# A change to a kernel

A Trainium2 kernel in Tile for eight cores. Each change is traced through the code before it is run; then its result is given, and at the end why.

## The inputs

From the reference program:

~~~python
kernel_name = 'mk_audio_tower_d1_tok_audfeat512_r4_936d05'
~~~

The reference program's inputs, by name, type and shape, before any split over the cores:

~~~text
x: bfloat16 [64, 32, 250]
L0_tok_W_ve: bfloat16 [128, 32]
L0_tok_b_ve: bfloat16 [128]
L0_tok_W_lin: bfloat16 [128, 128]
L0_tok_b_lin: bfloat16 [128]
L0_attn_w_qkv: bfloat16 [384, 128]
L0_attn_w_out: bfloat16 [128, 128]
L0_attn_b_out: bfloat16 [128]
L0_ffn_attn_w: bfloat16 [128, 1]
L0_ffn_attn_b: bfloat16 [1]
L0_ffn_gate_w: bfloat16 [128, 8]
L0_ffn_gate_b: bfloat16 [8]
L0_ffn_w1: bfloat16 [8, 128, 512]
L0_ffn_b1: bfloat16 [8, 512]
L0_ffn_w2: bfloat16 [8, 512, 128]
L0_ffn_b2: bfloat16 [8, 128]
~~~

## The kernel

This version passes the check below.

~~~python
import math
from contextlib import ExitStack
import numpy as np
import ml_dtypes
import concourse.bass as bass
import concourse.tile as tile
from concourse import mybir
from concourse.libnrt import (
    PhysicalAddress,
    get_dma_mask_from_physical,
    logical_to_physical_core_id,
)
F32 = mybir.dt.float32
BF = mybir.dt.bfloat16
U32 = mybir.dt.uint32
ACTF = mybir.ActivationFunctionType
ALU = mybir.AluOpType
AX = mybir.AxisListType
T = 250
HT = 125
D = 128
NB = 8
NH = 8
NE = 8
ALPHA = 0.1
DECAY = -math.log(0.9)
EPS = 1e-5
def input_shard_spec():
    return {"x": (("core_a", "core_b", "hbm"), None, None)}
def _smoothing():
    a = np.zeros((T, T))
    a[0, 0] = 1.0
    for t in range(1, T):
        a[t] = (1 - ALPHA) * a[t - 1]
        a[t, t] += ALPHA
    m = 0.5 * (a + a[::-1, ::-1])
    d = np.zeros((T, T))
    for t in range(1, T):
        d[t, t] = 1.0
        d[t, t - 1] = -1.0
    return m @ d
def _consts():
    p = np.arange(128)
    eye = np.eye(128)
    cen = eye - 1.0 / 128
    mdt = _smoothing().T
    md = np.zeros((128, 2, T))
    md[:HT] = mdt.reshape(2, HT, T).transpose(1, 0, 2)
    diag = np.zeros((128, HT))
    k = np.arange(HT)
    diag[:HT] = np.exp(DECAY * np.maximum(k[:, None] - k[None, :], 0))
    q = np.arange(T)
    fq = np.zeros((128, T))
    fk = np.zeros((128, T))
    for j in range(4):
        r = 32 * j + 16
        fq[r] = 1.0
        fk[r] = np.where(q < HT, -q, 0)
        fq[r + 1] = (q >= HT)
        fk[r + 1] = np.where(q >= HT, -q, 0)
        fq[r + 2] = np.where(q < HT, -q, 0)
        fk[r + 2] = (q >= HT)
        fk[r + 3] = 1.0
    row0 = np.zeros((128, T))
    row0[0] = 1.0
    oc = np.full((128, 2), 1.0 / 128)
    dadd = np.zeros((128, HT))
    dadd[:HT] = np.maximum(k[:, None] - k[None, :], 0)
    a = np.concatenate([eye, cen, md.reshape(128, 2 * T)], axis=1)
    b = np.concatenate([diag, p[:, None], fq, fk, row0, oc, dadd], axis=1)
    return a.astype(ml_dtypes.bfloat16), b.astype(ml_dtypes.bfloat16)
def kernel(tc, ins, outs):
    nc = tc.nc
    PE, DVE, ACT, POOL, SP = nc.tensor, nc.vector, nc.scalar, nc.gpsimd, nc.sync
    out = outs[0]
    ca_np, cb_np = _consts()
    ca_d = nc.inline_tensor(ca_np, name="const_a")
    cb_d = nc.inline_tensor(cb_np, name="const_b")
    with ExitStack() as st:
        cp = st.enter_context(tc.sbuf_pool(name="consts", bufs=1))
        wk = st.enter_context(tc.sbuf_pool(name="work", bufs=2))
        ps_sc = st.enter_context(tc.psum_pool(name="ps_sc", bufs=2))
        ps_o = st.enter_context(tc.psum_pool(name="ps_o", bufs=1))
        ps_m = st.enter_context(tc.psum_pool(name="ps_m", bufs=3))
        def mt(shape, dt, name):
            return ps_m.tile(shape, dt, name=name, tag="m")
        nc.scalar.preload_act_table_set("exp_and_others")
        x_sb = cp.tile([128, 2, T], BF, name="x_sb")
        SP.dma_start(out=x_sb[:], in_=ins["x"][:, :, :].rearrange("(g b) c t -> (b c) g t", g=2))
        ca = cp.tile([128, 256 + 2 * T], BF, name="ca")
        ACT.dma_start(out=ca[:], in_=ca_d[:, :])
        ident = ca[:, 0:128]
        cen = ca[:, 128:256]
        mdt = ca[:, 256:].rearrange("p (c t) -> p c t", c=2)
        wlin = cp.tile([128, 128], BF, name="wlin")
        ACT.dma_start(out=wlin[:], in_=ins["L0_tok_W_lin"][:, :])
        wve = cp.tile([128, 32], BF, name="wve")
        ACT.dma_start(out=wve[:], in_=ins["L0_tok_W_ve"][:, :])
        wqkv = cp.tile([128, 3, 128], BF, name="wqkv")
        SP.dma_start(out=wqkv[:], in_=ins["L0_attn_w_qkv"][:, :].rearrange("(i o) h -> o i h", i=3))
        cb = cp.tile([128, 126 + 3 * T + 2 + HT], BF, name="cb")
        SP.dma_start(out=cb[:], in_=cb_d[:, :])
        ediag = cb[0:HT, 0:HT]
        fq = cb[:, 126:126 + T]
        fk = cb[:, 126 + T:126 + 2 * T]
        row0 = cb[:, 126 + 2 * T:126 + 3 * T]
        dadd = cb[0:HT, 126 + 3 * T + 2:]
        onec = cb[:, 126 + 3 * T:126 + 3 * T + 1]
        bcol = cp.tile([128, 3], BF, name="bcol")
        for i, nm in enumerate(["L0_tok_b_ve", "L0_tok_b_lin", "L0_attn_b_out"]):
            SP.dma_start(out=bcol[:, i:i + 1], in_=ins[nm][:].rearrange("(p o) -> p o", o=1))
        wout = cp.tile([128, 128], BF, name="wout")
        SP.dma_start(out=wout[:], in_=ins["L0_attn_w_out"][:, :])
        aw = cp.tile([128, 1], BF, name="aw")
        SP.dma_start(out=aw[:], in_=ins["L0_ffn_attn_w"][:, :])
        gw_b = cp.tile([128, NE], BF, name="gw_b")
        SP.dma_start(out=gw_b[:], in_=ins["L0_ffn_gate_w"][:, :])
        gb_b = cp.tile([128, NE], BF, name="gb_b")
        SP.dma_start(
            out=gb_b[:],
            in_=ins["L0_ffn_gate_b"][:].rearrange("(o e) -> o e", o=1).to_broadcast([128, NE]),
        )
        w2p = cp.tile([128, 4, 256], BF, name="w2p")
        POOL.memset(w2p[:], 0.0)
        wq_p = cp.tile([128, 8, 32], BF, name="wq_p")
        POOL.memset(wq_p[:], 0.0)
        wk_p = cp.tile([128, 8, 32], BF, name="wk_p")
        POOL.memset(wk_p[:], 0.0)
        brow = cp.tile([128, 128], BF, name="brow")
        POOL.memset(brow[:], 0.0)
        NQ = 3
        qpads, vaugs = [], []
        for i in range(NQ):
            qp = cp.tile([128, 2, 4, T], BF, name=f"qpad{i}")
            POOL.memset(qp[:], 0.0)
            qpads.append(qp)
            va = cp.tile([HT, 2, NH, 17], BF, name=f"vaug{i}")
            DVE.memset(va[:], 1.0)
            vaugs.append(va)
        mhalf = cp.tile([HT, 4], F32, name="mhalf")
        DVE.memset(mhalf[:], -0.5)
        b1p = cp.tile([128, 512], BF, name="b1p")
        DVE.memset(b1p[:], 0.0)
        b2p = cp.tile([128, 128], BF, name="b2p")
        DVE.memset(b2p[:], 0.0)
        POOL.dma_start(out=b1p[0:NE, :], in_=ins["L0_ffn_b1"][:, :])
        POOL.dma_start(out=b2p[0:NE, :], in_=ins["L0_ffn_b2"][:, :])
        NH_BUF = 3
        hbufs = []
        for i in range(NH_BUF):
            hb = cp.tile([128, 4, 256], BF, name=f"hbuf{i}")
            POOL.memset(hb[:, :, T:256], 0.0)
            hbufs.append(hb)
        w1s = [cp.tile([128, 512], BF, name=f"w1s{i}") for i in range(2 * NB)]
        w2s = [cp.tile([128, 4, 128], BF, name=f"w2s{i}") for i in range(2 * NB)]
        xT_ps = mt([HT, 2, 2, 128], BF, "xT_ps")
        for g in range(2):
            for c in range(2):
                PE.transpose(xT_ps[:, c, g, :], x_sb[:, g, c * HT:(c + 1) * HT], ident)
        xT = cp.tile([HT, 2, 2, 128], BF, name="xT")
        ACT.copy(xT[:], xT_ps[:])
        wl_ps = mt([128, 256], F32, "wl_ps")
        PE.matmul(wl_ps[:], lhsT=wlin[:], rhs=ca[:, 0:256], start=True, stop=True)
        wl = cp.tile([128, 256], BF, name="wl")
        DVE.tensor_copy(wl[:], wl_ps[:])
        wve4 = cp.tile([128, 4, 32], BF, name="wve4")
        DVE.tensor_copy(wve4[:], wve[:].unsqueeze(1).to_broadcast([128, 4, 32]))
        xs_ps = mt([128, 2, T], F32, "xs_ps")
        for g in range(2):
            for c in range(2):
                PE.matmul(
                    xs_ps[:, g, :], lhsT=xT[:, c, g, :], rhs=mdt[0:HT, c, :],
                    start=(g == 0 and c == 0), stop=(c == 1), skip_group_check=True,
                )
        xs = cp.tile([128, 2, T], BF, name="xs")
        ACT.copy(xs[:], xs_ps[:])
        w2_ps = mt([128, 256], F32, "w2_ps")
        PE.matmul(w2_ps[:], lhsT=wve4[:].rearrange("p a b -> p (a b)"), rhs=wl[:], start=True, stop=True)
        for s in range(4):
            DVE.tensor_copy(w2p[32 * s:32 * s + 32, s, :], w2_ps[32 * s:32 * s + 32, :])
        bt_ps = mt([128, 4], F32, "bt_ps")
        PE.matmul(bt_ps[:, 0:1], lhsT=wl[:, 0:128], rhs=bcol[:, 0:1], start=True, stop=False, skip_group_check=True)
        PE.matmul(bt_ps[:, 0:1], lhsT=ident, rhs=bcol[:, 1:2], start=False, stop=True, skip_group_check=True)
        PE.matmul(bt_ps[:, 1:2], lhsT=wl[:, 0:128], rhs=bcol[:, 0:1], start=False, stop=False, skip_group_check=True)
        PE.matmul(bt_ps[:, 1:2], lhsT=ident, rhs=bcol[:, 1:2], start=False, stop=False, skip_group_check=True)
        PE.matmul(bt_ps[:, 1:2], lhsT=ident, rhs=bcol[:, 2:3], start=False, stop=True, skip_group_check=True)
        btok = cp.tile([128, 2], BF, name="btok")
        DVE.tensor_copy(btok[:], bt_ps[:, 0:2])
        bc_ps = mt([128, 2], F32, "bc_ps")
        PE.matmul(bc_ps[:], lhsT=cen, rhs=btok[:], start=True, stop=True)
        bc = cp.tile([128, 2], F32, name="bc")
        DVE.tensor_copy(bc[:], bc_ps[:])
        fqb = cp.tile([128, NB, T], BF, name="fqb")
        def prep_qkv():
            for i, dst in enumerate([wq_p, wk_p]):
                t_ps = mt([128, 128], F32, "wt_ps")
                PE.matmul(t_ps[:], lhsT=wqkv[:, i, :], rhs=ident, start=True, stop=True)
                DVE.tensor_copy(dst[:, :, 0:16], t_ps[:].rearrange("p (h d) -> p h d", h=8))
            t_ps = mt([128, 128], F32, "wt_ps")
            PE.matmul(t_ps[:], lhsT=wqkv[:, 2, :], rhs=ident, start=True, stop=True)
            DVE.tensor_copy(wv[:], t_ps[:])
            DVE.tensor_copy(fqb[:], fq.unsqueeze(1).to_broadcast([128, NB, T]))
        def prep_rest():
            wo_ps = mt([128, 256], F32, "wo_ps")
            PE.matmul(wo_ps[:], lhsT=wout[:], rhs=ca[:, 0:256], start=True, stop=True)
            DVE.tensor_copy(wo[:], wo_ps[:])
            br_ps = mt([1, 128], F32, "br_ps")
            PE.matmul(br_ps[:], lhsT=btok[:, 1:2], rhs=ident, start=True, stop=True)
            DVE.tensor_copy(brow[0:1, :], br_ps[:])
            DVE.tensor_copy(awb[:], aw[:].to_broadcast([128, 128]))
            DVE.tensor_copy(gaw[:, 0:NE], gw_b[:])
            DVE.tensor_copy(gaw[:, NE:NE + 1], aw[:])
            DVE.tensor_copy(gb[:], gb_b[:])
            DVE.tensor_copy(iota[:], cb[:, 125:126])
        wv = cp.tile([128, 128], BF, name="wv")
        wo = cp.tile([128, 256], BF, name="wo")
        awb = cp.tile([128, 128], BF, name="awb")
        gaw = cp.tile([128, NE + 1], BF, name="gaw")
        gb = cp.tile([128, NE], F32, name="gb")
        iota = cp.tile([128, 1], F32, name="iota")
        def layernorm(src_ps, bias_col, dst, sq_eng):
            hc = wk.tile([128, 2, T], BF, name="hc", tag="hc", bufs=3)
            ACT.activation(hc[:], src_ps[:, :, :], ACTF.Identity, bias=bias_col)
            yield 1
            sq = wk.tile([128, 2, T], BF, name="sq", tag="sq")
            sq_eng.tensor_tensor(out=sq[:], in0=hc[:], in1=hc[:], op=ALU.mult)
            yield 2
            var_ps = mt([HT, 4], F32, "var_ps")
            for i in range(2):
                for c in range(2):
                    PE.matmul(
                        var_ps[:, 2 * i + c:2 * i + c + 1], lhsT=sq[:, i, c * HT:(c + 1) * HT],
                        rhs=onec, start=(i == 0 and c == 0), stop=True, skip_group_check=True,
                    )
            yield 1
            var = wk.tile([HT, 4], F32, name="var", tag="var")
            DVE.tensor_scalar(out=var[:], in0=var_ps[:], scalar1=EPS, scalar2=None, op0=ALU.add)
            rs = wk.tile([HT, 4], BF, name="rs", tag="rs")
            POOL.tensor_tensor(out=rs[:], in0=var[:], in1=mhalf[:], op=ALU.pow)
            yield 2
            rb_ps = mt([128, 2, T], F32, "rb_ps")
            for i in range(2):
                for c in range(2):
                    PE.matmul(
                        rb_ps[:, i, c * HT:(c + 1) * HT],
                        lhsT=rs[:, 2 * i + c:2 * i + c + 1].to_broadcast([HT, 128]),
                        rhs=ident[0:HT, 0:HT], start=(i == 0 and c == 0), stop=True, skip_group_check=True,
                    )
            yield 1
            DVE.tensor_tensor(out=dst[:], in0=hc[:], in1=rb_ps[:, :, :], op=ALU.mult)
        n1 = [cp.tile([128, 2, T], BF, name=f"n1_{p}") for p in range(NB // 2)]
        n2 = [cp.tile([128, 2, T], BF, name=f"n2_{p}") for p in range(NB // 2)]
        attnT = [cp.tile([128, T], BF, name=f"attnT{b}") for b in range(NB)]
        oh = cp.tile([128, NB, 2], BF, name="oh")
        b1c = cp.tile([128, 4, NB], F32, name="b1c")
        gts = cp.tile([128, NB, 2], F32, name="gts")
        idx = cp.tile([128, NB, 8], U32, name="idx")
        def stage_ln1(p):
            h_ps = mt([128, 2, T], F32, "h_ps")
            for i in range(2):
                b = 2 * p + i
                PE.matmul(
                    h_ps[:, i, :], lhsT=w2p[:, b % 4, 128:256], rhs=xs[:, b // 4, :],
                    start=(i == 0), stop=True, skip_group_check=True,
                )
            yield 1
            yield from layernorm(h_ps, bc[:, 0:1], n1[p], DVE if p < 2 else POOL)
        qkv = {}
        def stage_qkv(b):
            nT = n1[b // 2][:, b % 2, :]
            q_ps = mt([128, 2, T], F32, "q_ps")
            for g in range(2):
                PE.matmul(
                    q_ps[:, g, :], lhsT=wq_p[:, 4 * g:4 * g + 4, :].rearrange("p a b -> p (a b)"), rhs=nT,
                    start=(g == 0), stop=True, skip_group_check=True,
                )
            yield 1
            q_sb = wk.tile([128, 2, T], BF, name="q_sb", tag="q_sb")
            DVE.scalar_tensor_tensor(
                out=q_sb[:], in0=q_ps[:], scalar=1.0 / (4.0 * DECAY),
                in1=fqb[:, b, :].unsqueeze(1).to_broadcast([128, 2, T]), op0=ALU.mult, op1=ALU.add,
            )
            qp = qpads[b % NQ]
            for j in range(4):
                if b == 0 and j % 2:
                    ACT.copy(qp[32 * j:32 * j + 32, :, j, :], q_sb[32 * j:32 * j + 32, :, :])
                else:
                    POOL.tensor_copy(qp[32 * j:32 * j + 32, :, j, :], q_sb[32 * j:32 * j + 32, :, :])
            k_ps = mt([128, 2, T], F32, "k_ps")
            for g in range(2):
                PE.matmul(
                    k_ps[:, g, :], lhsT=wk_p[:, 4 * g:4 * g + 4, :].rearrange("p a b -> p (a b)"), rhs=nT,
                    start=(g == 0), stop=True, skip_group_check=True,
                )
            yield 1
            k_sb = wk.tile([128, 2, T], BF, name="k_sb", tag="k_sb", bufs=3)
            DVE.tensor_tensor(
                out=k_sb[:], in0=k_ps[:], in1=fk.unsqueeze(1).to_broadcast([128, 2, T]), op=ALU.add
            )
            va = vaugs[b % NQ]
            qkv[b] = (qp, k_sb, va)
            v_ps = mt([HT, 2, 128], F32, "v_ps")
            for c in range(2):
                PE.matmul(
                    v_ps[:, c, :], lhsT=nT[:, c * HT:(c + 1) * HT], rhs=wv[:],
                    start=(c == 0), stop=True, skip_group_check=True,
                )
            yield 1
            DVE.tensor_copy(va[:, :, :, 0:16], v_ps[:].rearrange("p c (h d) -> p c h d", h=8))
        tiles = {}
        outs_ps = {}
        def score(t):
            b, c, g = t // 4, t // 2 % 2, t % 2
            qp, k_sb, _ = qkv[b]
            sc = ps_sc.tile([128, 2, 512], F32, name="sc", tag="sc")
            for jj in range(2):
                PE.matmul(
                    sc[0:HT, jj, 0:500], lhsT=k_sb[:, g, c * HT:(c + 1) * HT],
                    rhs=qp[:, g, 2 * jj:2 * jj + 2, :].rearrange("p a t -> p (a t)"),
                    start=True, stop=not diag_on_pe(t), skip_group_check=True,
                )
            if diag_on_pe(t):
                for jj in range(2):
                    PE.matmul(
                        sc[0:HT, jj, 0:500].rearrange("p (a t) -> p a t", a=2)[:, :, c * HT:(c + 1) * HT],
                        lhsT=ident[0:HT, 0:HT], rhs=dadd.unsqueeze(1).to_broadcast([HT, 2, HT]),
                        start=False, stop=True, skip_group_check=True,
                    )
            tiles[t] = sc
        def diag_on_pe(t):
            return t // 2 % 2 == 1
        def expo(t):
            sc = tiles[t]
            pt = wk.tile([HT, 4, T], BF, name="pt", tag="pt", bufs=5)
            ACT.activation(
                pt[:].rearrange("p (a j) t -> p a (j t)", a=2), sc[0:HT, :, 0:500], ACTF.Exp, scale=DECAY
            )
            tiles[t] = pt
        def diag(t):
            if diag_on_pe(t):
                return
            c = t // 2 % 2
            pt = tiles[t]
            DVE.tensor_tensor(
                out=pt[:, :, c * HT:(c + 1) * HT], in0=pt[:, :, c * HT:(c + 1) * HT],
                in1=ediag.unsqueeze(1).to_broadcast([HT, 4, HT]), op=ALU.mult,
            )
        def pv(t):
            b, c, g = t // 4, t // 2 % 2, t % 2
            va = qkv[b][2]
            if t % 4 == 0:
                outs_ps[b] = ps_o.tile([128, 2, NH, 17], F32, name="po", tag="po")
            po, pt = outs_ps[b], tiles.pop(t)
            for j in range(4):
                h = 4 * g + j
                for qc in range(2):
                    PE.matmul(
                        po[:, qc, h, :], lhsT=pt[:, j, 122 * qc:122 * qc + 128], rhs=va[:, c, h, :],
                        start=(c == 0 and g == 0 and j == 0 and qc == 0), stop=(c == 1),
                        skip_group_check=True,
                    )
        def attn_out(b):
            po = outs_ps.pop(b)
            rec = wk.tile([128, 2, NH], F32, name="rec", tag="rec")
            DVE.reciprocal(rec[:], po[:, :, :, 16])
            a_sb = wk.tile([128, 2, NH, 16], BF, name="a_sb", tag="a_sb")
            DVE.tensor_tensor(
                out=a_sb[:], in0=po[:, :, :, 0:16], in1=rec[:].unsqueeze(3).to_broadcast([128, 2, NH, 16]),
                op=ALU.mult,
            )
            yield 1
            at_ps = mt([128, 2, 128], BF, "at_ps")
            for qc in range(2):
                PE.transpose(at_ps[:, qc, :], a_sb[:, qc].rearrange("p h d -> p (h d)"), ident)
            yield 1
            DVE.tensor_copy(attnT[b][:, 0:HT], at_ps[:, 0, 0:HT])
            DVE.tensor_copy(attnT[b][:, HT:T], at_ps[:, 1, 3:128])
        def stage_post(p):
            r_ps = mt([128, 2, T], F32, "r_ps")
            for i in range(2):
                b = 2 * p + i
                PE.matmul(r_ps[:, i, :], lhsT=w2p[:, b % 4, 128:256], rhs=xs[:, b // 4, :],
                          start=(i == 0), stop=False, skip_group_check=True)
                PE.matmul(r_ps[:, i, :], lhsT=wo[:, 128:256], rhs=attnT[b][:],
                          start=False, stop=True, skip_group_check=True)
            yield 1
            yield from layernorm(r_ps, bc[:, 1:2], n2[p], POOL)
            yield 1
            s_ps = mt([128, 2, T], F32, "s_ps")
            PE.matmul(s_ps[:].rearrange("p a t -> p (a t)"), lhsT=awb[:],
                      rhs=n2[p][:].rearrange("p a t -> p (a t)"), start=True, stop=True)
            gs_ps = mt([HT, 2, 2, 9], F32, "gs_ps")
            for i in range(2):
                for c in range(2):
                    PE.matmul(gs_ps[:, i, c, :], lhsT=n2[p][:, i, c * HT:(c + 1) * HT], rhs=gaw[:],
                              start=(i == 0 and c == 0), stop=True, skip_group_check=True)
            yield 1
            mx_s = wk.tile([128, 2], F32, name="mx_s", tag="mx_s")
            DVE.tensor_reduce(out=mx_s[:], in_=s_ps[:], axis=AX.X, op=ALU.max)
            g_sb = wk.tile([HT, 2, 2, 9], F32, name="g_sb", tag="g_sb")
            DVE.tensor_copy(g_sb[:], gs_ps[:])
            sd = wk.tile([HT, 2, 2], F32, name="sd", tag="sd")
            DVE.tensor_tensor(out=sd[:], in0=g_sb[:, :, :, 8], in1=mx_s[0:HT, :].unsqueeze(2).to_broadcast([HT, 2, 2]),
                              op=ALU.subtract)
            DVE.memset(g_sb[:, :, :, 8], 1.0)
            yield 1
            th = half_tanh(sd[:].rearrange("p i c -> p (i c)"), HT, 4)
            yield 1
            e = wk.tile([HT, 4], F32, name="e", tag="e")
            exp_of_tanh(e[:], th, HT, 4)
            yield 1
            lg_ps = mt([128, 2, 9], F32, "lg_ps")
            for i in range(2):
                for c in range(2):
                    PE.matmul(lg_ps[:, i, :], lhsT=e[:, 2 * i + c:2 * i + c + 1].to_broadcast([HT, 128]),
                              rhs=g_sb[:, i, c, :], start=(i == 0 and c == 0), stop=(c == 1), skip_group_check=True)
            yield 1
            n, b0 = 2, 2 * p
            rse = wk.tile([128, 2, 1], F32, name="rse", tag="rse")
            DVE.reciprocal(rse[:], lg_ps[:, :, 8:9])
            lg = wk.tile([128, n, NE], F32, name="lg", tag="lg")
            for i in range(2):
                DVE.scalar_tensor_tensor(out=lg[:, i, :], in0=lg_ps[:, i, 0:8], scalar=rse[:, i, :], in1=gb[:],
                                         op0=ALU.mult, op1=ALU.add)
            mx = wk.tile([128, n, 8], F32, name="mx", tag=f"mx{n}")
            bs = [b0, b0 + 1]
            for i, b in enumerate(bs):
                DVE.max(mx[:, i, :], lg[:, i, :])
            for i, b in enumerate(bs):
                DVE.max_index(idx[:, b, :], mx[:, i, :], lg[:, i, :])
                for k in range(2):
                    ex_id = SP.value_load(idx[0:1, b, k:k + 1], min_val=0, max_val=NE - 1)
                    SP.dma_start(
                        out=w1s[2 * b + k][:],
                        in_=ins["L0_ffn_w1"][bass.ds(ex_id, 1), :, :].rearrange("e d h -> d (e h)"),
                    )
                    SP.dma_start(
                        out=w2s[2 * b + k][:],
                        in_=ins["L0_ffn_w2"][bass.ds(ex_id, 1), :, :].rearrange("e (p c) o -> p (e c) o", c=4),
                    )
            df = wk.tile([128, n * 8], F32, name="df", tag=f"df{n}")
            DVE.tensor_tensor(out=df[:].rearrange("p (a e) -> p a e", a=n), in0=mx[:],
                              in1=mx[:, :, 0:1].to_broadcast([128, n, 8]), op=ALU.subtract)
            idf = wk.tile([128, n, 2], F32, name="idf", tag=f"idf{n}")
            DVE.tensor_copy(idf[:], idx[:, b0:b0 + n, 0:2])
            DVE.tensor_scalar(out=oh[:, b0:b0 + n, :], in0=idf[:], scalar1=iota[:], scalar2=None, op0=ALU.is_equal)
            yield 1
            th = half_tanh(df[:], 128, n * 8)
            bs_ps = mt([128, 4, n], F32, "bs_ps")
            for c in range(4):
                PE.matmul(bs_ps[:, c, :], lhsT=b1p[:, c::4], rhs=oh[:, b0:b0 + n, 1],
                          start=(c == 0), stop=True, skip_group_check=True)
            yield 1
            DVE.tensor_copy(b1c[:, :, b0:b0 + n], bs_ps[:])
            ex = wk.tile([128, n, 8], F32, name="ex", tag=f"ex{n}")
            exp_of_tanh(ex[:].rearrange("p a e -> p (a e)"), th, 128, n * 8)
            z = wk.tile([128, n], F32, name="z", tag=f"z{n}")
            DVE.tensor_reduce(out=z[:], in_=ex[:], axis=AX.X, op=ALU.add)
            z2 = wk.tile([128, n], F32, name="z2", tag=f"z2{n}")
            DVE.tensor_tensor(out=z2[:], in0=ex[:, :, 0], in1=ex[:, :, 1], op=ALU.add)
            z3 = wk.tile([128, n], F32, name="z3", tag=f"z3{n}")
            DVE.scalar_tensor_tensor(out=z3[:], in0=z[:], scalar=1e-9, in1=z2[:], op0=ALU.mult, op1=ALU.add)
            rz = wk.tile([128, n], F32, name="rz", tag=f"rz{n}")
            DVE.reciprocal(rz[:], z3[:])
            DVE.tensor_tensor(out=gts[:, b0:b0 + n, :], in0=ex[:, :, 0:2],
                              in1=rz[:].unsqueeze(2).to_broadcast([128, n, 2]), op=ALU.mult)
        def half_tanh(src, m, n):
            th = wk.tile([m, n], F32, name="th", tag=f"th{n}")
            ACT.activation(th[:], src, ACTF.Tanh, scale=0.5)
            return th
        def exp_of_tanh(dst, th, m, n):
            den = wk.tile([m, n], F32, name="den", tag=f"den{n}")
            DVE.tensor_scalar(out=den[:], in0=th[:], scalar1=-1.0, scalar2=1.0, op0=ALU.mult, op1=ALU.add)
            rden = wk.tile([m, n], F32, name="rden", tag=f"rden{n}")
            DVE.reciprocal(rden[:], den[:])
            DVE.scalar_tensor_tensor(out=dst, in0=th[:], scalar=1.0, in1=rden[:], op0=ALU.add, op1=ALU.mult)
        def ffn_hidden(b, k):
            nT = n2[b // 2][:, b % 2, :]
            w1k = w1s[2 * b + k]
            h_ps = ps_sc.tile([128, 2, 512], F32, name="h_ps", tag="sc")
            for c in range(4):
                o = h_ps[:, c // 2, (c % 2) * T:(c % 2) * T + T]
                PE.matmul(o, lhsT=w1k[:, c::4], rhs=nT, start=(c % 2 == 0), stop=(k == 1), skip_group_check=True)
                if k == 0:
                    PE.matmul(o, lhsT=b1p[:, c::4], rhs=oh[:, b, 0:1].to_broadcast([128, T]),
                              start=False, stop=True, skip_group_check=True)
            return h_ps
        def ffn_gelu(b, k, h_ps):
            h_sb = hbufs[(2 * b + k) % NH_BUF]
            if k == 0:
                ACT.activation(
                    h_sb[:, :, 0:T].rearrange("p (a j) t -> p a j t", a=2),
                    h_ps[:, :, 0:500].rearrange("p a (j t) -> p a j t", j=2), ACTF.Gelu,
                )
            else:
                for c in range(4):
                    ACT.activation(h_sb[:, c, 0:T], h_ps[:, c // 2, (c % 2) * T:(c % 2) * T + T], ACTF.Gelu,
                                   bias=b1c[:, c, b:b + 1])
            return h_sb
        def ffn_out(b, k, h_sb, y_ps):
            for j in range(2):
                for c in range(4):
                    PE.matmul(
                        y_ps[:, k, j, :], lhsT=h_sb[:, c, j::2], rhs=w2s[2 * b + k][:, c, :],
                        start=(k == 0 and c == 0 and j == 0), stop=False, skip_group_check=True,
                    )
                PE.matmul(y_ps[:, k, j, :], lhsT=oh[:, b, k:k + 1].to_broadcast([128, 128]), rhs=b2p[:],
                          start=False, stop=True, skip_group_check=True)
        def ffn_residual(b):
            r_ps = mt([HT, 2, 128], F32, "r1_ps")
            for j in range(2):
                PE.matmul(r_ps[:, j, :], lhsT=xs[:, b // 4, j::2], rhs=w2p[:, b % 4, 0:128],
                          start=(j == 0), stop=False, skip_group_check=True)
                PE.matmul(r_ps[:, j, :], lhsT=attnT[b][:, j::2], rhs=wo[:, 0:128],
                          start=False, stop=False, skip_group_check=True)
                PE.matmul(r_ps[:, j, :], lhsT=row0[:, 0:HT], rhs=brow[:],
                          start=False, stop=True, skip_group_check=True)
            return r_ps
        def ffn_gelu_out(y_ps):
            eo = wk.tile([HT, 2, 256], BF, name="eo", tag="eo")
            ACT.activation(eo[:], y_ps[0:HT].rearrange("p k j o -> p k (j o)"), ACTF.Gelu)
            return eo
        def ffn_combine(b, eo, r_ps):
            acc = wk.tile([HT, 256], F32, name="acc", tag="acc")
            DVE.scalar_tensor_tensor(
                out=acc[:], in0=eo[:, 0, :], scalar=gts[0:HT, b, 0:1], in1=r_ps[:].rearrange("p j o -> p (j o)"),
                op0=ALU.mult, op1=ALU.add,
            )
            r = round_of(b)
            DVE.scalar_tensor_tensor(
                out=o_sb[r][:, b - R0[r], :], in0=eo[:, 1, :], scalar=gts[0:HT, b, 1:2], in1=acc[:],
                op0=ALU.mult, op1=ALU.add,
            )
        RN = [2, 2, 2, 1, 1]
        R0 = [sum(RN[:r]) for r in range(len(RN))]
        o_sb = [cp.tile([HT, n, 256], BF, name=f"o_sb{r}") for r, n in enumerate(RN)]
        gath = [cp.tile([HT, 8, n, 256], BF, name=f"gath{r}") for r, n in enumerate(RN)]
        out_v = out[:, :, :].rearrange("(r b) (p j) o -> p r b (j o)", r=8, j=2)
        def round_of(b):
            return max(r for r in range(len(RN)) if R0[r] <= b)
        with tc.collective(
            replica_groups=[list(range(8))], shared_outs=[g[:] for g in gath], sems=len(RN)
        ) as cc:
            E = mybir.EngineType
            with tc.manual_schedule(engines={E.Activation, E.PE, E.DVE, E.Pool}):
                side = []
                def start(gen, delay=0):
                    side.append([delay, gen])
                def tick():
                    for task in list(side):
                        task[0] -= 1
                        if task[0] <= 0:
                            try:
                                task[0] = next(task[1])
                            except StopIteration:
                                side.remove(task)
                def drain(gen):
                    for _ in gen:
                        pass
                ln0, ln1 = stage_ln1(0), stage_ln1(1)
                next(ln0)
                next(ln0)
                next(ln0)
                prep_qkv()
                next(ln0)
                next(ln1)
                next(ln1)
                prep_rest()
                next(ln0)
                next(ln1)
                next(ln0)
                next(ln1)
                drain(ln0)
                drain(stage_qkv(0))
                start(ln1)
                NT = 4 * NB
                POST_AT = {8 * p + 12: p for p in range(NB // 2)}
                score(0)
                t = 0
                while t < NT + 2:
                    if t == 0:
                        start(stage_qkv(1))
                    if t in (0, 8):
                        start(stage_ln1(2 if t == 0 else 3))
                    if t % 4 == 3 and t // 4 + 2 < NB:
                        start(stage_qkv(t // 4 + 2))
                    if t + 1 < NT:
                        score(t + 1)
                    if t < NT:
                        expo(t)
                    if t >= 5 and (t - 5) % 4 == 0:
                        start(attn_out((t - 5) // 4))
                    if t in POST_AT:
                        p = POST_AT[t]
                        start(stage_post(p))
                    if 0 <= t - 1 < NT:
                        diag(t - 1)
                    if 0 <= t - 2 < NT:
                        pv(t - 2)
                    tick()
                    t += 1
                units = [(b, k) for b in range(NB) for k in range(2)]
                ys, hps, hsb, eos, res = {}, {}, {}, {}, {}
                for u in range(len(units) + 4):
                    if u == 1:
                        start(stage_post(3))
                    if u < len(units):
                        hps[u] = ffn_hidden(*units[u])
                    if 0 <= u - 1 < len(units):
                        hsb[u - 1] = ffn_gelu(*units[u - 1], hps.pop(u - 1))
                    if u >= 4 and u % 2 == 0 and (u - 4) // 2 < NB:
                        b = (u - 4) // 2
                        eos[b] = ffn_gelu_out(ys.pop(b))
                        res[b] = ffn_residual(b)
                    if 0 <= u - 2 < len(units):
                        b, k = units[u - 2]
                        if k == 0:
                            ys[b] = mt([128, 2, 2, 128], F32, "y_ps")
                        ffn_out(b, k, hsb.pop(u - 2), ys[b])
                    for _ in range(3):
                        tick()
                    if u >= 4 and u % 2 == 0 and (u - 4) // 2 < NB:
                        b = (u - 4) // 2
                        ffn_combine(b, eos.pop(b), res.pop(b))
                        finish_batch(tc, cc, b, RN, R0, o_sb, gath, out_v)
def finish_batch(tc, cc, b, RN, R0, o_sb, gath, out_v):
    for r, n in enumerate(RN):
        if b == R0[r] + n - 1:
            send(tc, cc, r, R0[r], n, o_sb, gath, out_v)
def send(tc, cc, r, b0, n, o_sb, gath, out_v):
    nc = tc.nc
    for arm in tc.SwitchCoreId([mybir.EngineType.Pool, mybir.EngineType.SP], n=256):
        rank = arm.logical % 8
        base = arm.logical - rank
        par = arm.node_id_4 & 1
        phys0 = logical_to_physical_core_id(base, par, trn_type="TRN2")
        if rank == 0:
            total = sum(
                bin(get_dma_mask_from_physical(logical_to_physical_core_id(base + k, par, trn_type="TRN2"), phys0)).count("1")
                for k in range(1, 8)
            )
            nc.sync.dma_start(out=out_v[:, 0, b0:b0 + n, :], in_=o_sb[r][:])
            if r == 0:
                cc.wait_entry_barrier(synchronizes=[g[:] for g in gath])
            cc.wait_inc(cc.sems[r], total, acquire=[gath[r][:]])
            for i in range(n):
                nc.sync.dma_start(out=out_v[:, 1:8, b0 + i, :], in_=gath[r][:, 1:8, i, :])
        else:
            me = int(arm) % 128
            pa = PhysicalAddress.from_phys(phys0)
            cc.remote_dma(
                gath[r][:, rank], o_sb[r][:], remote_sem=cc.sems[r], pid=pa.pnc, routing_id=pa.rid,
                dma_engine_mask=get_dma_mask_from_physical(me, phys0),
            )
~~~

## The check

Each version is built for the chip and then run in the instruction-level simulator with its race detector on. The run must end, and the outputs must be finite and agree with the reference within bounds. A version can fail by a data race, a semaphore race, a deadlock, NaN or inf, wrong values, a read of memory that it has not written, or a refusal by the build. The simulator fills memory that was never written with NaN and refuses most reads of bytes that still belong to an earlier tile. Tile gives a tile its slot at its first write; tiles of one tag take their slots in the order in which the code first writes them, while other ready work may be reordered; a deadlock over slots is found when the kernel is built.

## Change 1, to the kernel above

~~~diff
--- before.py
+++ after.py
@@ -25,6 +25,7 @@
 ALPHA = 0.1
 DECAY = -math.log(0.9)
 EPS = 1e-5
+LIMIT = 64.0
 def input_shard_spec():
     return {"x": (("core_a", "core_b", "hbm"), None, None)}
 def _smoothing():
@@ -66,8 +67,9 @@
     oc = np.full((128, 2), 1.0 / 128)
     dadd = np.zeros((128, HT))
     dadd[:HT] = np.maximum(k[:, None] - k[None, :], 0)
+    bm = (p[:, None] // 32 == p[None, :] // 32).astype(float)
     a = np.concatenate([eye, cen, md.reshape(128, 2 * T)], axis=1)
-    b = np.concatenate([diag, p[:, None], fq, fk, row0, oc, dadd], axis=1)
+    b = np.concatenate([diag, p[:, None], fq, fk, row0, oc, dadd, np.zeros((128, 1)), bm], axis=1)
     return a.astype(ml_dtypes.bfloat16), b.astype(ml_dtypes.bfloat16)
 def kernel(tc, ins, outs):
     nc = tc.nc
@@ -98,13 +100,14 @@
         ACT.dma_start(out=wve[:], in_=ins["L0_tok_W_ve"][:, :])
         wqkv = cp.tile([128, 3, 128], BF, name="wqkv")
         SP.dma_start(out=wqkv[:], in_=ins["L0_attn_w_qkv"][:, :].rearrange("(i o) h -> o i h", i=3))
-        cb = cp.tile([128, 126 + 3 * T + 2 + HT], BF, name="cb")
+        cb = cp.tile([128, 126 + 3 * T + 2 + HT + 1 + 128], BF, name="cb")
         SP.dma_start(out=cb[:], in_=cb_d[:, :])
         ediag = cb[0:HT, 0:HT]
         fq = cb[:, 126:126 + T]
         fk = cb[:, 126 + T:126 + 2 * T]
         row0 = cb[:, 126 + 2 * T:126 + 3 * T]
-        dadd = cb[0:HT, 126 + 3 * T + 2:]
+        dadd = cb[0:HT, 126 + 3 * T + 2:126 + 3 * T + 2 + HT]
+        bmask = cb[:, 126 + 3 * T + 3 + HT:]
         onec = cb[:, 126 + 3 * T:126 + 3 * T + 1]
         bcol = cp.tile([128, 3], BF, name="bcol")
         for i, nm in enumerate(["L0_tok_b_ve", "L0_tok_b_lin", "L0_attn_b_out"]):
@@ -190,7 +193,7 @@
         PE.matmul(bc_ps[:], lhsT=cen, rhs=btok[:], start=True, stop=True)
         bc = cp.tile([128, 2], F32, name="bc")
         DVE.tensor_copy(bc[:], bc_ps[:])
-        fqb = cp.tile([128, NB, T], BF, name="fqb")
+        fqb = cp.tile([128, NB, 2, T], BF, name="fqb")
         def prep_qkv():
             for i, dst in enumerate([wq_p, wk_p]):
                 t_ps = mt([128, 128], F32, "wt_ps")
@@ -199,7 +202,7 @@
             t_ps = mt([128, 128], F32, "wt_ps")
             PE.matmul(t_ps[:], lhsT=wqkv[:, 2, :], rhs=ident, start=True, stop=True)
             DVE.tensor_copy(wv[:], t_ps[:])
-            DVE.tensor_copy(fqb[:], fq.unsqueeze(1).to_broadcast([128, NB, T]))
+            DVE.tensor_copy(fqb[:].rearrange("p b g t -> p (b g) t"), fq.unsqueeze(1).to_broadcast([128, 2 * NB, T]))
         def prep_rest():
             wo_ps = mt([128, 256], F32, "wo_ps")
             PE.matmul(wo_ps[:], lhsT=wout[:], rhs=ca[:, 0:256], start=True, stop=True)
@@ -248,6 +251,103 @@
                     )
             yield 1
             DVE.tensor_tensor(out=dst[:], in0=hc[:], in1=rb_ps[:, :, :], op=ALU.mult)
+        flag = cp.tile([1, 1], U32, name="flag")
+        def guard_check():
+            gm = []
+            for w_p in (wq_p, wk_p):
+                g_ps = mt([128, 2, 128], F32, "gm_ps")
+                for g in range(2):
+                    w = w_p[:, 4 * g:4 * g + 4, :].rearrange("p a b -> p (a b)")
+                    PE.matmul(g_ps[:, g, :], lhsT=w, rhs=w, start=(g == 0), stop=True, skip_group_check=True)
+                g_sb = wk.tile([128, 2, 128], BF, name="gm", tag="gm")
+                DVE.tensor_tensor(out=g_sb[:], in0=g_ps[:], in1=bmask.unsqueeze(1).to_broadcast([128, 2, 128]), op=ALU.mult)
+                gm.append(g_sb)
+            yield 1
+            bs = []
+            for x, y in ((0, 1), (1, 0)):
+                b_ps = mt([128, 2, 128], F32, "gb_ps")
+                for g in range(2):
+                    PE.matmul(b_ps[:, g, :], lhsT=gm[x][:, g, :], rhs=gm[y][:, g, :],
+                              start=(g == 0), stop=True, skip_group_check=True)
+                b_sb = wk.tile([128, 2, 128], BF, name="gB", tag="gB")
+                DVE.tensor_copy(b_sb[:], b_ps[:])
+                bs.append(b_sb)
+            yield 1
+            b2_ps = []
+            for x, y in ((1, 0), (0, 1)):
+                b_ps = mt([128, 2, 128], F32, "gb2_ps")
+                for g in range(2):
+                    PE.matmul(b_ps[:, g, :], lhsT=bs[x][:, g, :], rhs=bs[y][:, g, :],
+                              start=(g == 0), stop=True, skip_group_check=True)
+                b2_ps.append(b_ps)
+            b2 = wk.tile([128, 2, 128], F32, name="gB2", tag="gB2", bufs=1)
+            DVE.tensor_copy(b2[:], b2_ps[0][:])
+            yield 1
+            rows = wk.tile([128, 2], F32, name="rows", tag="rows", bufs=1)
+            prod = wk.tile([128, 2, 128], F32, name="prod", tag="prod", bufs=1)
+            for g in range(2):
+                DVE.scalar_tensor_tensor(out=prod[:, g, :], in0=b2[:, g, :], scalar=1.0, in1=b2_ps[1][:, g, :],
+                                         op0=ALU.mult, op1=ALU.mult, accum_out=rows[:, g:g + 1])
+            hm = wk.tile([128, 4], F32, name="hm", tag="hm", bufs=1)
+            DVE.tensor_copy(hm[:], bmask[:, 0::32])
+            yield 1
+            tr_ps = mt([1, 2, 4], F32, "tr_ps")
+            for g in range(2):
+                PE.matmul(tr_ps[:, g, :], lhsT=rows[:, g:g + 1], rhs=hm[:], start=(g == 0), stop=True, skip_group_check=True)
+            yield 1
+            ok = wk.tile([1, 8], F32, name="ok", tag="ok", bufs=1)
+            DVE.tensor_scalar(out=ok[:], in0=tr_ps[:].rearrange("p g h -> p (g h)"), scalar1=(4.0 * LIMIT / D) ** 8,
+                              scalar2=None, op0=ALU.is_le)
+            okm = wk.tile([1, 1], F32, name="okm", tag="okm", bufs=1)
+            DVE.tensor_reduce(out=okm[:], in_=ok[:], axis=AX.X, op=ALU.min)
+            DVE.tensor_scalar(out=flag[:], in0=okm[:], scalar1=-1.0, scalar2=1.0, op0=ALU.mult, op1=ALU.add)
+        def true_row_max():
+            mm = cp.tile([HT, 2, 2, 4, 32], BF, name="mm")
+            DVE.memset(mm[:], 0.0)
+            with tc.For_i(0, 4, 1) as i:
+                h_ps = mt([128, 2, T], F32, "h_ps")
+                for a in range(2):
+                    PE.matmul(h_ps[:, a, :], lhsT=w2p[:, bass.ds(i, 1), 128:256].rearrange("p s o -> p (s o)"),
+                              rhs=xs[:, a, :], start=(a == 0), stop=True, skip_group_check=True)
+                nx = wk.tile([128, 2, T], BF, name="nx", tag="nx", bufs=1)
+                for _ in layernorm(h_ps, bc[:, 0:1], nx, DVE):
+                    pass
+                for a in range(2):
+                    q_ps = mt([128, 2, T], F32, "q_ps")
+                    k_ps = mt([128, 2, T], F32, "k_ps")
+                    for g in range(2):
+                        PE.matmul(q_ps[:, g, :], lhsT=wq_p[:, 4 * g:4 * g + 4, :].rearrange("p a b -> p (a b)"),
+                                  rhs=nx[:, a, :], start=(g == 0), stop=True, skip_group_check=True)
+                        PE.matmul(k_ps[:, g, :], lhsT=wk_p[:, 4 * g:4 * g + 4, :].rearrange("p a b -> p (a b)"),
+                                  rhs=nx[:, a, :], start=(g == 0), stop=True, skip_group_check=True)
+                    qx = wk.tile([128, 2, T], BF, name="qx", tag="qx", bufs=1)
+                    DVE.scalar_tensor_tensor(
+                        out=qx[:], in0=q_ps[:], scalar=1.0 / (4.0 * DECAY),
+                        in1=fq.unsqueeze(1).to_broadcast([128, 2, T]), op0=ALU.mult, op1=ALU.add,
+                    )
+                    kx = wk.tile([128, 2, T], BF, name="kx", tag="kx", bufs=1)
+                    DVE.tensor_tensor(out=kx[:], in0=k_ps[:], in1=fk.unsqueeze(1).to_broadcast([128, 2, T]), op=ALU.add)
+                    qp = qpads[0]
+                    for j in range(4):
+                        DVE.tensor_copy(qp[32 * j:32 * j + 32, :, j, :], qx[32 * j:32 * j + 32, :, :])
+                    for g in range(2):
+                        for j in range(4):
+                            for c in range(2):
+                                e_ps = mt([HT, T], F32, "e_ps")
+                                PE.matmul(e_ps[:], lhsT=qp[:, g, j, c * HT:(c + 1) * HT], rhs=kx[:, g, :],
+                                          start=True, stop=False, skip_group_check=True)
+                                PE.matmul(e_ps[:, c * HT:(c + 1) * HT], lhsT=dadd, rhs=ident[0:HT, 0:HT],
+                                          start=False, stop=True, skip_group_check=True)
+                                DVE.tensor_reduce(out=mm[:, c, g, j, 19:20], in_=e_ps[:], axis=AX.X, op=ALU.max, negate=True)
+                    f_ps = mt([128, 2, T], F32, "f_ps")
+                    for g in range(2):
+                        for c in range(2):
+                            PE.matmul(f_ps[:, g, c * HT:(c + 1) * HT], lhsT=mm[:, c, g].rearrange("p a b -> p (a b)"),
+                                      rhs=ident[0:HT, 0:HT], start=(g == 0 and c == 0), stop=True, skip_group_check=True)
+                    DVE.tensor_tensor(
+                        out=fqb[:, bass.ds(i + 4 * a, 1), :, :].rearrange("p b g t -> p (b g) t"), in0=f_ps[:],
+                        in1=fq.unsqueeze(1).to_broadcast([128, 2, T]), op=ALU.add,
+                    )
         n1 = [cp.tile([128, 2, T], BF, name=f"n1_{p}") for p in range(NB // 2)]
         n2 = [cp.tile([128, 2, T], BF, name=f"n2_{p}") for p in range(NB // 2)]
         attnT = [cp.tile([128, T], BF, name=f"attnT{b}") for b in range(NB)]
@@ -278,7 +378,7 @@
             q_sb = wk.tile([128, 2, T], BF, name="q_sb", tag="q_sb")
             DVE.scalar_tensor_tensor(
                 out=q_sb[:], in0=q_ps[:], scalar=1.0 / (4.0 * DECAY),
-                in1=fqb[:, b, :].unsqueeze(1).to_broadcast([128, 2, T]), op0=ALU.mult, op1=ALU.add,
+                in1=fqb[:, b, :, :], op0=ALU.mult, op1=ALU.add,
             )
             qp = qpads[b % NQ]
             for j in range(4):
@@ -562,15 +662,25 @@
                 next(ln0)
                 next(ln0)
                 prep_qkv()
+                gc = guard_check()
                 next(ln0)
+                next(gc)
                 next(ln1)
+                next(gc)
                 next(ln1)
+                next(gc)
                 prep_rest()
+                next(gc)
                 next(ln0)
+                next(gc)
                 next(ln1)
                 next(ln0)
                 next(ln1)
+                drain(gc)
                 drain(ln0)
+                unsafe = nc.values_load(flag[0:1, 0:1], min_val=0, max_val=1)
+                with tc.If(unsafe > 0):
+                    true_row_max()
                 drain(stage_qkv(0))
                 start(ln1)
                 NT = 4 * NB
~~~

### Trace

1. Hunks in order.
 - `LIMIT = 64.0`: a host constant.
 - `_consts`: appends one zero column and `bm` (128 columns) to `b`.
 - `cb`: widened; `dadd` now has an end; `bmask` is new.
 - `fqb`: becomes [128, 8, 2, 250], and its fill is reshaped.
 - `flag`, `guard_check`, `true_row_max`: new PSUM tiles under tag "m" (3 slots); new work tags gm, gB, gB2, rows, prod, hm, ok, okm, nx, qx, kx; constants `flag` and `mm`.
 - `stage_qkv`: reads `fqb[:, b, :, :]`.
 - Schedule: five `next(gc)`, then `drain(gc)`, `values_load`, and `tc.If` around `true_row_max()`.

2. Constant columns. The host array has 125+1+750+2+125+1+128 = 1132 columns, and the tile has 126+750+2+125+1+128 = 1132. `dadd` spans 878 to 1003. `bmask` starts at 126+750+3+125 = 1004 and runs to 1132, which is 128 columns. The zero column is 1003. The old slices keep their positions. `bmask[:, 0::32]` gives columns 0, 32, 64, 96, which are the four head masks. All bytes come from the one load of `cb`. Closed.

3. `fqb`. The fill writes [128, 16, 250] through "p b g t -> p (b g) t" from `fq`, so all 8 batches × 2 groups are written in `prep_qkv`. The first reader, `stage_qkv(0)`, comes later on DVE. Its shape [128, 2, 250] equals that of `q_ps`. Growth is 4000 bytes per partition, and the other additions are a few KiB. The large residents (gather 32 KiB, expert weights 32 KiB, padding and hidden buffers near 18 KiB) leave wide room, so no byte sum is needed.

4. Do the guard's PSUM tiles run tag "m" out of slots? Before the first `next(gc)`, ln0 has opened `var_ps`, and its `h_ps` was read by the ACT copy.
 - gc 1: two `gm_ps`, each read by DVE at once. Live afterwards: var(ln0).
 - `next(ln1)`: h(ln1). Live: 2.
 - gc 2: two `gb_ps`, each copied before the next is needed; one free slot suffices.
 - `next(ln1)`: ACT reads h(ln1) and frees it.
 - gc 3: both `gb2_ps` live with var(ln0), 3 in all; the first is copied into `b2`, leaving 2.
 - `prep_rest`: `wo_ps`, then `br_ps`, use the third slot in turn.
 - gc 4: the products read `b2_ps[1]`, which frees it.
 - `next(ln0)`: reads var(ln0), which frees it.
 - gc 5: `tr_ps`. Then rb(ln0) and var(ln1): 3 live.
 - `drain(gc)` frees tr; `drain(ln0)` frees rb.
 No first write needs a fourth slot, and each release precedes the writer that waits for it in the fixed engine order. Strict rotation would already collide with var(ln0) in the old sequence, so reuse of any free slot is the workable reading. No cycle.

5. Work tags in the guard. `gm` and `gB` take the default two buffers and have exactly two tiles each. The others have `bufs=1` and one tile each. Both `gm` are last read by gc 2 and both `gB` by gc 3, with no third allocation. Closed.

6. Operand legality. `scalar_tensor_tensor` takes `b2` in SBUF and `b2_ps[1]` in PSUM; the Trainium skill's PSUM page allows a VectorE instruction one tensor input from PSUM. The accumulator goes to F32 `rows`. The mask product and the copies also have at most one PSUM input. The trace matmul has both operands F32. No Pool instruction gains a PSUM operand. Every PSUM write of VectorE is absent here: outputs are in SBUF.

7. Accumulation bits in the guard. Each pair uses `start=(g == 0)`, then no start at g=1 on other columns. Per the Trainium skill's PSUM page, the first clears the bank's bits over the quadrants written, so the second overwrites its own columns. In `tr_ps`, M=1 and columns 0–3 and 4–7 behave likewise. Sound.

8. Meaning of the flag. Gram blocks Gq and Gk give B=GqGk and its transpose. `b2_ps[0]` = B·B and `b2_ps[1]` = its transpose. The elementwise product sums to tr(B⁴) per head, a bound on σ⁸. The limit is (4·64/128)⁸ = 256. `okm` is 1 when every head is under it, so the flag is 1−1 = 0, otherwise 1. Both convert exactly to U32. The load range 0..1 fits. `flag` is written by the last DVE line of `drain(gc)`, before `values_load` in program order, with Tile ordering the read.

9. The branch, if taken: are slots enough? var(ln1) stays live across it, leaving two. h, then var, then rb are one at a time. `q_ps` and `k_ps` are both live while the four matmuls run: total 3. They are read by `qx` and `kx` before `e_ps`. Sixteen `e_ps` per a, each reduced by DVE, fit in two slots; `f_ps` follows. Tag `hc` has 3 buffers: hc(ln1) live, plus the loop's. Tags nx, qx, kx are rewritten after their last readers. No cycle.

10. Branch values. `e_ps` for c=0 covers rows q 0–124 and 250 keys; the `dadd` product adds max(k−q,0) on the diagonal block, as the PE path does transposed. The negated maximum lands in `mm[..., 19]`, so `f_ps` puts it on row 32j+19. There `fq` is 0 and `fk` is 1 (r+3 with r=32j+16). A per-query shift leaves softmax unchanged, even rounded to bf16. `mm` is memset first, so its other columns are zero. Batch index i+4a, i 0..3, covers 0..7; `w2p` index i equals b%4 and `xs` index a equals b//4. Correct.

11. Shared `qpads[0]`. The branch writes only diagonal blocks by DVE; `stage_qkv(0)` overwrites those same blocks through Pool and ACT. Off-diagonal zeros survive. Tile tracks both accesses of the tile, and the If is scheduled as a unit. Are live side tiles touched? ln1's `hc` and `var_ps` are not reallocated. No race.

12. Weighing. The riskiest new access is the branch's `q_ps`/`k_ps` pair beside var(ln1), closed by `drain(gc)` and `drain(ln0)` freeing the other two slots beforehand. Runtime control flow within the manual schedule and the dynamic `fqb` index leave some builder risk that the printed lines do not settle. No fault was found, so a pass is forecast.

Verdict before the run: it passes the check (chance of passing: 74 in 100).

### Result

The version deadlocked.

~~~text
concourse.bass_interp.DeadlockException: Deadlock detected!
Tile h_ps_407 (needed by I-392, BassTileConditionalBlock from kernel.py::682) is waiting for a slot of tag 'm' of pool 'ps_m' (bufs=3); only 1 of that tag's slots is held (by var_ps_367), but this control-flow block can't start until as many are free as its body uses.
If the tiles on a line above must be live at the same time, raise bufs= for their tag or give some of them another tag.
Core 0, ins I-599, InstMatmult from kernel.py::373 deadlocked waiting for instruction I-392, BassTileConditionalBlock from kernel.py::682 to start in instruction I-599
Core 0, ins I-599, InstMatmult from kernel.py::373 deadlocked waiting for instruction I-593, InstMatmult from kernel.py::345 to start in instruction I-599
Core 0, ins I-600, InstMatmult from kernel.py::373 deadlocked waiting for instruction I-593, InstMatmult from kernel.py::345 to start in instruction I-600
Core 0, ins I-600, InstMatmult from kernel.py::373 deadlocked waiting for instruction I-599, InstMatmult from kernel.py::373 to start in instruction I-600
Core 0, ins I-602, InstTensorScalarPtr from kernel.py::379 deadlocked waiting for instruction I-599, InstMatmult from kernel.py::373 to complete in instruction I-602
Core 0, ins I-602, InstTensorScalarPtr from kernel.py::379 deadlocked waiting for instruction I-513, InstTensorTensor from kernel.py::347 to complete in instruction I-602
Core 0, ins I-602, InstTensorScalarPtr from kernel.py::379 deadlocked waiting for instruction I-600, InstMatmult from kernel.py::373 to complete in instruction I-602
Core 0, ins I-602, InstTensorScalarPtr from kernel.py::379 deadlocked waiting for instruction I-392, BassTileConditionalBlock from kernel.py::682 to start in instruction I-602
Core 0, ins I-602, InstTensorScalarPtr from kernel.py::379 deadlocked waiting for instruction I-593, InstMatmult from kernel.py::345 to start in instruction I-602
Core 0, ins I-603, InstTensorCopy from kernel.py::388 deadlocked waiting fo
~~~

## Trying a fix

The message says that the block of line 682, `with tc.If(unsafe > 0)`, cannot start: its body's `h_ps_407` needs tag 'm', which has three slots; `var_ps_367` holds one, and the block wants all that its body uses free at its start. The holder is ln1's `var_ps`: the fourth `next(ln1)` writes it, and only the fifth step, `DVE.tensor_scalar(out=var[:]...`, reads it. `start(ln1)` puts that step after the If. The block waits for a release that the fixed engine order places behind it. The wait lines on 373, 379 and 388 are followers in `stage_qkv(0)`; the last is cut. Step 9 counted slots inside the body, not at entry. The change's If between the fourth step and `start(ln1)` set it off. A repair must finish ln1 first; draining it also frees `hc`.

~~~diff
--- before.py
+++ after.py
@@ -679,9 +679,9 @@
                 drain(gc)
                 drain(ln0)
+                drain(ln1)
                 unsafe = nc.values_load(flag[0:1, 0:1], min_val=0, max_val=1)
                 with tc.If(unsafe > 0):
                     true_row_max()
                 drain(stage_qkv(0))
-                start(ln1)
                 NT = 4 * NB
                 POST_AT = {8 * p + 12: p for p in range(NB // 2)}
~~~

At the If no tile of tag "m" has a reader left behind the block: `drain(gc)`, `drain(ln0)` and `drain(ln1)` have traced them all, so three slots can be free. ln1 needs one slot for `rb_ps`, after its `var_ps` read. `n1[1]` is ready before `stage_qkv(2)`. The remaining risk is a fault the deadlock hid inside the block: the runtime loop, the dynamic slices, or the branch's own slot use. That risk is moderate. Chance of passing: 77 in 100.

The patched version passed the check.

The run confirms that the entry deadlock is gone and that the block builds; the patched version was not run on a chip. The patch cures the fault. "A repair must finish ln1 first" is too strong: one `next(ln1)` would read `var_ps` and release it, though no run tested that. "Step 9 counted slots inside the body, not at entry" is too short: step 9 did count `var_ps` as held, but compared the two slots left with the most tiles live at once. The text does not print whether `flag` sent the run into the branch, so the pass does not show that the branch's values are right. The full drain gives up the overlap of ln1's last two steps, the `rb_ps` matmuls and the write of `n1[1]`, with `stage_qkv(0)` and the main loop.

## Why change 1 failed

The rule that decides the case is the build's own: a control-flow block is placed as one unit and starts only when the slots its body uses, apart from those its own tiles already hold, are free together. With three slots of tag "m" and one held, two free ones did not suffice, so the block asked for all three. Before the change no block stood between ln1's fourth and fifth steps, so `var_ps` could stay open across `drain(stage_qkv(0))`, whose tiles took the other slots one by one.

On a chip. The build stops while the instructions are being ordered, so no program exists and nothing reaches a chip.

The trace in hindsight. Steps 9 and 12 went wrong. Step 9 says "var(ln1) stays live across it, leaving two" and ends "No cycle". It counted the most tiles live at one time inside the body, and assumed the block takes slots one by one as its tiles are first written. Step 11 itself says "the If is scheduled as a unit", but that was never applied to slots.

Two printed facts could have shown it: the held tile has its reader on the far side of the If, and the body writes many "m" tiles (`h_ps`, `var_ps`, `rb_ps`, `q_ps`, `k_ps`, `e_ps`, `f_ps`) in a tag of three. Step 9's "if taken" is also off, since the build must place the block whatever `flag` holds. Step 12 calls the case closed because `drain(gc)` and `drain(ln0)` free the other two slots. They do, but the block wants the third as well.

The slot counts of step 4 and the constants of steps 2 and 8 recount correctly.

To carry over. When a Tile control-flow block is inserted between a tile's first write and its last read, list every slot held at that point for each tag its body uses. Check that the block's whole demand, less the slots its own tiles already hold, is free before it starts, whether or not the branch is taken, rather than counting peak live tiles inside it.
